# A change to a kernel

A Trainium2 kernel in raw Bass. Each change is traced through the code before it is run; then its result is given, and at the end why.

## The inputs

From the reference program:

~~~python
kernel_name = 'mk_macaron_d2_jaxref_r8_0cad33'
~~~

The reference program's inputs, by name, type and shape:

~~~text
L0_attn_x: float32 [4, 256, 512]
L0_attn_wq: float32 [512, 512]
L0_attn_wk: float32 [512, 128]
L0_attn_wv: float32 [512, 128]
L0_attn_wo: float32 [512, 512]
L0_ffn_gate_w: float32 [8, 512]
L0_ffn_base_w: float32 [512, 512]
L0_ffn_base_b: float32 [512]
L0_ffn_lora_A: float32 [8, 16, 512]
L0_ffn_lora_B: float32 [8, 512, 16]
L1_attn_in_proj_w: float32 [18560, 512]
L1_attn_conv_w: float32 [10240, 1, 4]
L1_attn_conv_b: float32 [10240]
L1_attn_dt_bias: float32 [128]
L1_attn_D: float32 [128]
L1_attn_norm_w: float32 [8192]
L1_attn_out_proj_w: float32 [512, 8192]
L1_ffn_W_gate: float32 [1376, 512]
L1_ffn_W_up: float32 [1376, 512]
L1_ffn_W_down: float32 [512, 1376]
~~~

## The kernel

This version passes the check below. Parts that the changes do not touch are left out, as marked.

~~~python
from contextlib import ExitStack
import numpy as np
import concourse.bass as bass
from concourse import mybir
ALU = mybir.AluOpType
ACT = mybir.ActivationFunctionType
F32 = mybir.dt.float32
F32R = mybir.dt.float32r
BF16 = mybir.dt.bfloat16
AX = mybir.AxisListType
P = 128
B, S, D = 4, 256, 512
KC = D // P
NT = B * S // P
# ... lines 15 to 17 left out
HALF0 = W0 // 2
NH, NKV, HD = 32, 8, 16
NQKV = (NH + 2 * NKV) * HD
F = 1376
NF = -(-F // P)
MH, MP, NG, NST = 128, 64, 8, 128
# ... lines 24 to 31 left out
PX, PBC = 7, 5
CP_BC = NG * TPG * PX
CP_DT = CP_BC + NG * 2 * PBC
CP_END = CP_DT + 1
def build(nc, x_in, w0_in, b0_in, lb_in, wqkv_in, wo_in, fa_in, fb_in, ma_in, mb_in, dtw_in, chp_in, cst_in, out):
    ctx = ExitStack()
    top = [-(-nc.sbuf_base // 64) * 64]
    def place(name, shape, dt, at=None):
        size = int(np.prod(shape[1:])) * (2 if dt == BF16 else 4)
        where = top[0] if at is None else at
        t = nc.alloc_sbuf_tensor_at(name, shape, dt, offset=where)
        if at is None:
            top[0] += -(-size // 32) * 32
        assert where + size <= nc.sbuf_usable_end, name
        return t
    x = place("x", [P, NT, D], F32)
    xTh = place("xTh", [P, KC, NT * P], F32R)
    xTl = place("xTl", [P, KC, NT * P], F32R)
# ... lines 50 to 56 left out
    slotA_at = top[0]
    wAh = place("wAh", [P, SLOTA, 512], F32R)
    wAl = place("wAl", [P, SLOTA, 512], F32R)
    slotB_at = top[0]
    wBh = place("wBh", [P, SLOTB, 512], F32R)
    wBl = place("wBl", [P, SLOTB, 512], F32R)
    rawA = place("rawA", [P, SLOTA, 512], F32, slotA_at + SLOTA * 512 * 4)
    rawB = place("rawB", [P, SLOTB, 512], F32, slotB_at + SLOTB * 512 * 4)
    region = top[0]
    wqh = place("wqh", [P, KC, NQKV], F32R, slotA_at)
# ... lines 67 to 72 stand in the diff
    negb = place("negb", [P, 4, P], BF16)
    w0h = place("w0h", [P, KC, W0], F32R)
    w0l = place("w0l", [P, KC, W0], F32R)
    lbh = place("lbh", [P, D], F32R)
    lbl = place("lbl", [P, D], F32R)
# ... lines 78 to 87 left out
    vv = place("vv", [P, NT, NKV, 3 * HD], F32)
    kT_at = top[0]
    kT = place("kT", [P, 2, NT * P], F32)
    kBD = [place("kBD0", [P, 2, 2, 4, 2 * P], F32R), place("kBD1", [P, 2, 2, 4, 2 * P], F32R, slotA_at)]
    w0raw = place("w0raw", [P, KC, W0], F32, kT_at)
    PS_SLOTS, RS = 5, 8
    pr_at = top[0]
    pr_a = place("pr_a", [P, 3, 2, 4, P], F32)
    pr_b = place("pr_b", [P, 2, 2, 4, P], F32, slotA_at + 16384)
    def probs(n):
# ... lines 98 to 103 stand in the diff
    def unit_heads(n, h):
        return range(4) if n % 16 < 8 else range(2 * h, 2 * h + 2)
    def second_halves(n):
        return 8 * (n // 16) + max(0, n % 16 - 7)
    LAG = 4
    wq_at = top[0]
    PT = place("PT", [P, 2, 4, 4, P], F32)
    wqraw = place("wqraw", [P, KC, NQKV], F32, wq_at)
    QK = (NH + NKV) * 2 * HD
    qk = place("qk", [P, 2, NH + NKV, 2 * HD], F32, pr_at)
# ... lines 114 to 121 stand in the diff
    top[0] = region
    gs = place("gs", [P, 2, 512], F32)
    hs = place("hs", [P, 2, 512], F32)
    hh = place("hh", [P, 2, 512], F32R)
    hl = place("hl", [P, 2, 512], F32R)
    top[0] = region
    dtt = place("dtt", [P, NT, MH], F32)
    ctok = place("ctok", [P, NT, MH], F32)
    wdt = place("wdt", [P, B, MH], F32)
    oacc_at = top[0]
    oacc = place("oacc", [P, NT, D], F32)
    csf = place("csf", [P, NT, P], F32, oacc_at)
    erow = place("erow", [P, B, P], F32, oacc_at + 4096)
# ... lines 135 to 139 left out
    cbO = place("cbO", [P, B, P], F32)
    xdt_at = top[0]
    xdt = place("xdt", [P, NT, P], F32)
    dA = place("dA", [P, NT, MH], F32, xdt_at)
    xo = place("xo", [P, B, P], F32)
    eb_at = top[0]
    eb = place("eb", [P, 2, 2, NT + B, P], F32)
    yT_at = top[0]
# ... lines 148 to 157 left out
    ps = ctx.enter_context(nc.psum_tensor("ps", [P, 8, 512], F32))
    scr = nc.dram_tensor("scr_decays", (MH, NT + B, P), F32, kind="Internal").ap()
# ... lines 160 to 168 left out
    w0_s = [sem(f"w0_loaded{kc}") for kc in range(KC)]
    lb_s, wq_s, wo_s, b0_s = (sem(n) for n in ("lb_loaded", "wqkv_loaded", "wo_loaded", "b0_loaded"))
    wres_hi, wres_lo = sem("resident_hi"), sem("resident_lo")
# ... lines 172 to 174 left out
    x_new = sem("x_tile_updated")
    ln_var, ln_rstd, ln_norm, ln_tp, ln_hi, ln_lo = (
        sem(n) for n in ("ln_variance", "ln_rstd", "ln_normalized", "ln_transposed", "ln_hi", "ln_lo"))
    dve_step = sem("dve_step")
    act_step = sem("act_step")
    l0_bias, l0_mm, l0_max, l0_exp, l0_lw = (sem(n) for n in ("l0_bias", "l0_products", "l0_max", "l0_exp", "l0_lw"))
    l0_lwt, l0_lwhi, l0_lwlo, l0_lora = (sem(n) for n in ("l0_lw_transposed", "l0_lw_hi", "l0_lw_lo", "l0_lora"))
    a_proj, a_v, a_rope, a_qkt, a_qt, a_kt = (
# ... lines 183 to 185 left out
    a_s, a_nm, a_exp, a_rc, a_p, a_tr, a_pt, a_pv, a_ohi, a_olo, a_o = (
        sem(n) for n in ("a_scores", "a_negmax", "a_exp", "a_recip", "a_probs", "a_probs_transposed", "a_probsT_ready",
# ... lines 188 to 217 left out
    XB = [0, 0, 8, 16, 24, 24 + NT * NG]
    A0M = 2 * 2 * NF
    A0G = A0M + 1
    NA_G = 2 + 2 * TPG
# ... lines 222 to 231 left out
    TBANK = YBANK
# ... lines 233 to 235 left out
    AHEAD = 4
    def ln_tile(k, t):
        return (k, t) if t < NT else (k + 1, t - NT)
# ... lines 239 to 280 left out
    def _(sp):
# ... lines 282 to 284 left out
        for kc in range(KC):
            sp.dma_start(w0raw[:, kc, :], w0_in[:, kc, :]).then_inc(w0_s[kc], 16)
# ... lines 287 to 293 left out
        def load_A(n, src, g=0, per=0):
# ... lines 295 to 303 left out
            sp.dma_start(rawA[:, slot, :], src).then_inc(rawA_s[slot], 16)
        def load_B(n, src, g=0, per=0):
# ... lines 306 to 312 left out
            sp.dma_start(rawB[:, slot, :], src).then_inc(rawB_s[slot], 16)
        def swiglu_loads(a0, b0, first):
            if first:
                sp.wait_ge(a_o, NT)
# ... lines 317 to 326 left out
        def mamba_A(i, g):
            src = ma_in[g * NA_G + i] if isinstance(g, int) else ma_in[bass.ds(g * NA_G + i, 1)].squeeze(0)
            load_A(A0G + i, src, g, NA_G)
        def mamba_B(i, g):
            src = mb_in[g * TPG + i] if isinstance(g, int) else mb_in[bass.ds(g * TPG + i, 1)].squeeze(0)
# ... lines 332 to 338 left out
        def step(v, g, last=False):
# ... lines 340 to 372 left out
        sp.dma_start(scr[:, NT:NT + B, :], erow[:, :, :]).then_inc(m_scr, 16)
# ... lines 374 to 382 left out
        for t in range(NT):
            sp.wait_ge(x_new, XB[5] + NT + t + 1)
# ... lines 385 to 387 left out
    def _(pool):
# ... lines 389 to 394 left out
        def split_lo(k, lo, raw, hi):
            pool.wait_ge(wres_hi, k + 1)
            nc.gpsimd.tensor_tensor(lo, raw, hi.bitcast(F32), ALU.subtract).then_inc(wres_lo, 1)
# ... lines 398 to 400 left out
        pool.wait_ge(w0_lo, KC)
# ... lines 402 to 405 left out
        def bias(i, k):
            for t in range(NT + AHEAD - 3):
                layer_rstd(*ln_tile(k, t + 3))
                if t < NT:
                    pool.wait_ge(ln_norm, 8 * k + t + 1)
                    pool.wait_ge(l0_lw, 8 * i + t + 1)
                    nc.gpsimd.tensor_tensor(x[:, t, :], x[:, t, :], bh[:, :], ALU.add).then_inc(l0_bias, 1)
# ... lines 413 to 436 left out
        for t in range(NT):
            if t == NT - 1:
                pool.wait_ge(a_proj, NT)
# ... lines 440 to 443 left out
            nc.gpsimd.tensor_tensor(qk[:, t % 2, 0:NH, HD:2 * HD].bitcast(F32R), qs[:, t % 2, :, :],
                                    qk[:, t % 2, 0:NH, 0:HD], ALU.subtract).then_inc(a_ql, 1)
# ... lines 446 to 499 left out
        def square(v, g, p):
            pool.wait_ge(m_yg, 2 * (g * TPG + v) + p + 1 + FREE)
            half = slice(512 * p, 512 * p + 512)
            y = gt[:, v % 2, half]
            if v == 0:
                pool.wait_ge(m_ss, g + FREE)
                nc.gpsimd.tensor_tensor(sq[:, half], y, y, ALU.mult).then_inc(m_sq, 1)
            else:
# ... lines 508 to 511 left out
                nc.gpsimd.tensor_tensor(sq[:, half], sq[:, half], sqt[:, :], ALU.add).then_inc(m_sq, 1)
# ... lines 513 to 516 left out
        def step(v, g, last=False, first=False):
# ... lines 518 to 529 left out
        def last_rstd(p):
            pool.wait_ge(m_var, NG + p + FREE)
            tiles = slice(4 * p, 4 * p + 4)
            nc.gpsimd.tensor_tensor(rstd[:, tiles], ss[:, tiles], cst[:, C_POW:C_POW + 4],
                                    ALU.pow).then_inc(m_rstd, 1)
        def finish():
            last_rstd(0)
            for t in range(AHEAD):
# ... lines 538 to 556 left out
    def _(act):
        def layer_hi(k, t, bank):
            act.wait_ge(ln_tp, 8 * k + t + 1)
            nc.scalar.activation(xTh[:, :, t * P:(t + 1) * P], ps[:, bank, :].rearrange("p (k t) -> p k t", k=KC),
                                 ACT.Copy).then_inc(ln_hi, 1)
        def normalise(k, t):
            a, n = t % 2, 8 * k + t
            act.wait_ge(ln_shift, SHIFTS[k] + t + 1)
            if n >= 2:
                act.wait_ge(ln_tp, n - 1)
            nc.scalar.activation(work[:, a, :], x[:, t, :], ACT.Identity, bias=bsh[:, a:a + 1],
                                 scale=brs[:, a:a + 1]).then_inc(ln_norm, 1)
        def w0_split(kc):
            act.wait_ge(w0_s[kc], 16)
            nc.scalar.activation(w0h[:, kc, :], w0raw[:, kc, :], ACT.Copy).then_inc(w0_hi, 1)
        def attention_constants():
            nc.scalar.activation(identb[:, :], ident, ACT.Copy).then_inc(act_step, 1)
            for j in range(4):
                nc.scalar.activation(negb[:, j, :], cst[:, C_NEG:C_NEG + P], ACT.Copy).then_inc(act_step, 1)
        w0_split(0)
        normalise(0, 0)
        w0_split(1)
        layer_hi(0, 0, 1)
        w0_split(2)
        w0_split(3)
        normalise(0, 1)
        act.wait_ge(lb_s, 16)
        nc.scalar.activation(lbh[:, :], lb_raw[:, :], ACT.Copy).then_inc(wres_hi, 1)
        def hi_A(n, g=0, per=0):
            act.wait_ge(rawA_s[n % SLOTA], g * (16 * per // SLOTA) + after_slot_fill(n, SLOTA))
            nc.scalar.activation(wAh[:, n % SLOTA, :], rawA[:, n % SLOTA, :], ACT.Copy).then_inc(A_hi, 1)
        def hi_B(n, g=0, per=0):
# ... lines 589 to 600 stand in the diff
                    n = 8 * i + t - 1
                    act.wait_ge(l0_lwt, n + 1)
                    if n >= 2:
                        act.wait_ge(l0_lora, n - 1)
                    nc.scalar.activation(lwTh[:, n % 2, :], ps[:, 0, 0:P], ACT.Copy).then_inc(l0_lwhi, 1)
                if 0 <= t < NT:
                    act.wait_ge(l0_max, 8 * i + t + 1)
                    nc.scalar.activation(e2[:, t % 2, :], v8[:, t % 2, 0:1], ACT.Exp, bias=v8[:, t % 2, 1:2],
# ... lines 609 to 611 left out
                if i == 0 and t == 2:
                    act.wait_ge(wq_s, 16)
                    nc.scalar.activation(wqh[:, :, :], wqraw[:, :, :], ACT.Copy).then_inc(wres_hi, 1)
                if i == 0 and t == 4:
                    act.wait_ge(wo_s, 16)
                    nc.scalar.activation(woh[:, :, :], worh[:, :, :], ACT.Copy).then_inc(wres_hi, 1)
# ... lines 618 to 622 left out
        def key_hi(b, j):
            rows = slice(32 * j, 32 * j + 32)
            act.wait_ge(a_kt, 2 * b + 2)
            act.wait_ge(pads, 2 + min(b, 1))
            if b >= 2:
                act.wait_ge(a_s, UNITS * (b - 1))
            nc.scalar.activation(kBD[b % 2][rows, 0, :, j, :], kT[rows, :, b * S:(b + 1) * S],
# ... lines 630 to 635 left out
                                     ACT.Copy).then_inc(a_qt, 1)
        for t in range(NT):
            if AHEAD <= t + 1 < NT:
                layer_hi(1, t + 1, 0)
# ... lines 640 to 646 stand in the diff
            act.wait_ge(a_rope, t + 1)
            if t >= 2:
                act.wait_ge(a_qkt, t - 1)
            nc.scalar.activation(qk[:, t % 2, 0:NH, 0:HD].bitcast(F32R), qs[:, t % 2, :, :],
# ... lines 651 to 653 left out
        def exps(n, h):
            m = unit(n, h)
            heads = unit_heads(n, h)
            wide = S if n % 16 >= 8 else P
            act.wait_ge(a_nm, m + 1)
# ... lines 659 to 665 stand in the diff
        for n in range(N + LAG + 2):
            n3 = n - LAG
            if 0 <= n3 < 16 * B and n3 % 16 >= 8:
                act.wait_ge(a_tr2, second_halves(n3))
                if n3 % 4 == 0:
# ... lines 671 to 682 stand in the diff
                b, s = n // 16, n % 16
                if n == 2:
                    act.wait_ge(a_qkt, NT - 1)
                elif n == 3:
# ... lines 687 to 695 left out
                if b + 1 < B and 3 <= s < 7:
                    key_hi(b + 1, s - 3)
        experts(1, 2)
        def swiglu(i, k, a0, b0):
            steps = ln_steps(i, k)
            for s in range(2 * NF):
# ... lines 702 to 711 left out
                if s in steps:
                    layer_hi(*steps[s], 2 - 2 * (n % 2))
# ... lines 714 to 728 left out
        def fetch_starts(to, g, n):
            heads = slice(2 * TPG * g, 2 * TPG * g + n) if isinstance(g, int) else bass.ds(g * (2 * TPG), n)
            nc.scalar.activation(to[:, :, :], ctok[:, :, heads], ACT.Copy).then_inc(m_par, 1)
        def param(slot, tile, which):
            at = TPG * PX + tile * PBC + which if tile < 2 else (tile - 2) // 2 * PX + which
            return gpar[:, slot, at:at + 1]
        def conv_start(g, c, slot):
# ... lines 736 to 739 left out
            elif n == 5:
# ... lines 741 to 744 left out
        def conv_silu(g, c):
            tile, half = c // 2, slice(512 * (c % 2), 512 * (c % 2) + 512)
            act.wait_ge(m_tap, 3 * conv_index(g, c) + 3)
            if tile < 2:
                dst = (bT, cT)[tile][:, half]
                if not (isinstance(g, int) and g == 0):
                    act.wait_ge(m_cb, g * B)
# ... lines 752 to 777 left out
        def decay_exp(v, g, p):
            act.wait_ge(m_neg, 2 * (g * TPG + v) + p + 1)
            e = eb[:, v % 2, :, 4 * p:4 * p + 4, :].rearrange("p h t q -> p h (t q)")
            nc.scalar.activation(e, e, ACT.Exp, scale=-1.0).then_inc(m_exp, 1)
        def y_hi(g, v, p):
# ... lines 783 to 785 left out
            half = slice(512 * p, 512 * p + 512)
            nc.scalar.activation(yTh[:, v % 2, half], gt[:, v % 2, half], ACT.Copy,
                                 scale=param(0, 2 + 2 * v, 6)).then_inc(m_yhi, 1)
        def step(v, g, last=False, first=False):
# ... lines 790 to 865 left out
        def dt_act(p, i):
# ... lines 867 to 875 left out
            elif i == 2:
                nc.scalar.activation(dts[:, 2, cols], dts[:, 1, cols], ACT.Exp, scale=-1.0).then_inc(m_dts, 1)
# ... lines 878 to 896 left out
        def end_decays():
            act.wait_ge(m_ends, 2)
            nc.scalar.activation(wdt[:, :, :], wdt[:, :, :], ACT.Exp).then_inc(m_u, 1)
# ... lines 900 to 954 left out
        nc.scalar.activation(erow[:, :, :], csf[:, 1:NT:2, :], ACT.Exp).then_inc(m_erow, 1)
# ... lines 956 to 969 left out
    def _(dve):
# ... lines 971 to 975 left out
        def layer_stats(k, t):
            s = t % 2
            if k == 0:
                dve.wait_ge(x_in_s[t], 16)
            else:
                dve.wait_ge(x_new, XB[k] + t + 1)
            link(nc.vector.bn_stats(bst[:, s, :], x[:, t, :]))
            link(nc.vector.bn_aggr(bmv[:, s, :], bst[:, s, :]))
            nc.vector.tensor_scalar(brs[:, s:s + 1], bmv[:, s, 1:2], EPS, None, ALU.add).then_inc(ln_var, 1)
        def layer_norm(k, t):
# ... lines 986 to 989 left out
            nc.vector.tensor_scalar(work[:, s, :], x[:, t, :], bmv[:, s, 0:1], brs[:, s:s + 1],
                                    ALU.subtract, ALU.mult).then_inc(ln_norm, 1)
        def shift(k, t):
            a, n = t % 2, 8 * k + t
            dve.wait_ge(ln_rstd, n + 1)
            if n >= 2:
                dve.wait_ge(ln_norm, n - 1)
            nc.vector.tensor_scalar(bsh[:, a:a + 1], bmv[:, a, 0:1], brs[:, a:a + 1], -1.0, ALU.mult,
                                    ALU.mult).then_inc(ln_shift, 1)
        def layer_lo(k, t, bank):
            dve.wait_ge(ln_hi, 8 * k + t + 1)
            cols = slice(t * P, (t + 1) * P)
            nc.vector.tensor_tensor(xTl[:, :, cols], ps[:, bank, :].rearrange("p (k t) -> p k t", k=KC),
                                    xTh[:, :, cols].bitcast(F32), ALU.subtract).then_inc(ln_lo, 1)
        def layer(k, first, end, bank, update=None):
            for t in range(first, end + 2):
                if update and t < NT:
                    update(t)
                if t < NT:
                    layer_stats(k, t)
                if first <= t - 1 < NT:
# ... lines 1011 to 1027 stand in the diff
                layer_lo(0, 0, 1)
                w0_rest(2)
# ... lines 1030 to 1046 stand in the diff
                    m = t - 2
                    dve.wait_ge(l0_lora, 8 * i + m + 1)
                    dve.wait_ge(l0_bias, 8 * i + m + 1)
                    nc.vector.scalar_tensor_tensor(out=x[:, m, 0:HALF0], in0=ps[:, 2 + m % 3, 0:HALF0], scalar=0.5,
                                                   in1=x[:, m, 0:HALF0], op0=ALU.mult, op1=ALU.add)
                    nc.vector.scalar_tensor_tensor(out=x[:, m, HALF0:D], in0=ps[:, 5 + m % 3, 0:D - HALF0], scalar=0.5,
                                                   in1=x[:, m, HALF0:D], op0=ALU.mult,
                                                   op1=ALU.add).then_inc(x_new, 1)
# ... lines 1055 to 1059 left out
                if 0 <= t < NT:
                    s, bank = t % 2, 5 + t % 3
                    logits = ps[:, bank, W0 - E - HALF0:W0 - HALF0]
                    dve.wait_ge(l0_mm, 8 * i + t + 1)
# ... lines 1064 to 1070 left out
                    nc.vector.tensor_scalar(dn[:, s, 0:1], e2[:, s, :], 1.0, 0.5, ALU.add, ALU.mult)
# ... lines 1072 to 1074 left out
                    link(nc.vector.tensor_tensor(oh[:, s, 2, :], oh[:, s, 0, :], oh[:, s, 1, :], ALU.add))
                    if 8 * i + t >= 2:
                        dve.wait_ge(l0_lwt, 8 * i + t - 1)
                    nc.vector.scalar_tensor_tensor(
                        out=lw[:, s, :].rearrange("p (e r) -> p e r", e=E),
                        in0=ps[:, bank, D - HALF0:D - HALF0 + E * R].rearrange("p (e r) -> p e r", e=E),
# ... lines 1081 to 1084 left out
        def rope(t):
            dve.wait_ge(a_proj, t + 1)
            if t >= 1:
                dve.wait_ge(a_rope, t)
            if t >= 2:
                dve.wait_ge(a_qkt, t - 1)
                dve.wait_ge(a_ql, t - 1)
            c = t % 2
            cos, sin = (cst[:, at + HD * c:at + HD * (c + 1)] for at in (C_COS, C_SIN))
# ... lines 1094 to 1100 stand in the diff
                    last = nc.vector.tensor_tensor(
                        rs[:, h0:h0 + nh, 8 * o:8 * o + 8], src[:, :, 8 - 8 * o:16 - 8 * o],
                        sin[:, 8 * o:8 * o + 8].unsqueeze(1).to_broadcast([P, nh, 8]), ALU.mult)
            link(last)
            nc.vector.tensor_tensor(qs[:, t % 2, 0:24, :], qs[:, t % 2, 0:24, :], rs[:, 0:24, :], ALU.add)
            nc.vector.tensor_tensor(qs[:, t % 2, 24:32, :], rk[:, 0:8, :], rs[:, 24:32, :], ALU.add)
            nc.vector.tensor_tensor(qk[:, t % 2, NH:NH + NKV, :].rearrange("p h (w d) -> p h w d", w=2),
                                    rk[:, 8:16, :].unsqueeze(2).to_broadcast([P, NKV, 2, HD]),
                                    rs[:, 32:40, :].unsqueeze(2).to_broadcast([P, NKV, 2, HD]),
                                    ALU.add).then_inc(a_rope, 1)
        def attention():
            dve.wait_ge(wres_lo, 9)
            dve.wait_ge(ln_norm, 8 + AHEAD)
            layer_stats(1, AHEAD)
            layer_norm(1, AHEAD)
            layer_stats(1, AHEAD + 1)
            def keys(t):
                dve.wait_ge(a_qkt, t + 1)
                nc.vector.tensor_scalar(kT[:, :, t * P:(t + 1) * P], ps[:, 1, 0:256].rearrange("p (a t) -> p a t", a=2),
                                        HD ** -0.5, None, ALU.mult).then_inc(a_kt, 1)
            def negated_max(n, h):
# ... lines 1122 to 1128 stand in the diff
                    layer_lo(1, t + 1, 0)
                if AHEAD + 2 <= t + 3 < NT:
                    layer_stats(1, t + 3)
                if AHEAD + 1 <= t + 2 < NT:
                    layer_norm(1, t + 2)
# ... lines 1134 to 1136 left out
            N = 16 * B
            for n in range(N + LAG + 4):
                if n < N:
                    negated_max(n, 0)
                if 0 <= n - LAG < N:
                    n3 = n - LAG
# ... lines 1143 to 1147 left out
                if n < N and n % 16 >= 8:
                    negated_max(n, 1)
                if 0 <= n - 1 < N:
                    n1 = n - 1
                    dve.wait_ge(a_exp, unit(n1, 1 if n1 % 16 >= 8 else 0) + 1)
                    if n1 >= RS:
                        dve.wait_ge(a_p, n1 - RS + 1)
                    nc.vector.reciprocal(rc[:, n1 % RS, :], sm[:, n1 % RS, :]).then_inc(a_rc, 1)
                if n == 3:
                    keys(NT - 1)
# ... lines 1158 to 1170 stand in the diff
            steps = ln_steps(i, k)
            if i == 0:
                dve.wait_ge(ln_norm, 8 * k + AHEAD)
                layer_stats(k, AHEAD)
                layer_norm(k, AHEAD)
                layer_stats(k, AHEAD + 1)
            for s in range(2 * NF):
                n = 2 * NF * i + s
                if i == 1 and s == 1:
                    for t in range(AHEAD + 2, NT):
# ... lines 1181 to 1187 left out
                if s in steps:
                    layer_lo(*steps[s], 2 - 2 * (n % 2))
# ... lines 1190 to 1192 left out
                if s in steps:
# ... lines 1194 to 1196 left out
                    if t % 4 < 2:
                        layer_stats(kn, t + 2)
                if s == NF and i == 0:
                    layer_stats(k + 1, 0)
                    layer_norm(k + 1, 0)
                    layer_stats(k + 1, 1)
                if s % NF == NF - 1 and (i, s) != (0, 2 * NF - 1):
                    dve.wait_ge(m_out, DN[i] + s + 1)
                    for q in range(4):
                        t = 4 * (s // NF) + q
                        nc.vector.scalar_tensor_tensor(out=x[:, t, :], in0=ps[:, 4 + q, :], scalar=0.5, in1=x[:, t, :],
                                                       op0=ALU.mult, op1=ALU.add).then_inc(x_new, 1)
        def param(g, tile, which):
            if tile < 2:
                at = CP_BC + tile * PBC + which
                per = 2 * PBC
            else:
                at = (tile - 2) // 2 * PX + which
                per = TPG * PX
            if isinstance(g, int):
                at = at + g * per
                return chp[:, at:at + 1]
            return chp[:, bass.ds(g * per + at, 1)]
        def taps(g, c, which=(1, 2, 3)):
            n = conv_index(g, c)
            acc = conv_acc(g, c).rearrange("p (b l) -> p b l", b=2)
            src = ps[:, chunk_bank(g, c), :].rearrange("p (b l) -> p b l", b=2)
            for j in which:
# ... lines 1225 to 1228 left out
                nc.vector.scalar_tensor_tensor(out=acc[:, :, j:S], in0=src[:, :, 0:S - j],
                                               scalar=param(g, c // 2, 3 - j), in1=acc[:, :, j:S],
                                               op0=ALU.mult, op1=ALU.add).then_inc(m_tap, 1)
        def mask_cb(g, b):
            bank = CBANK[b % 2]
            dve.wait_ge(m_cb, B * g + b + 1)
# ... lines 1235 to 1237 left out
        def scale_x(v, g, p):
            k = g * TPG + v
            dve.wait_ge(m_tr, 2 * k + p + 1)
            h = slice(2 * k, 2 * k + 2) if isinstance(g, int) else bass.ds(2 * k, 2)
            src = ps[:, TBANK[p], :].rearrange("p (t h d) -> p t h d", t=4, h=2)
# ... lines 1243 to 1247 left out
        def decay_off(v, g, p):
# ... lines 1249 to 1257 left out
            if v == 0:
                dve.wait_ge(m_cbm, B * (g + 1))
# ... lines 1260 to 1267 left out
        def skip(g, v, p):
            k = 2 * (g * TPG + v) + p
            half = slice(512 * p, 512 * p + 512)
            dve.wait_ge(m_y, k + 1 + FREE)
            nc.vector.scalar_tensor_tensor(out=xc[:, v % 2, half], in0=xc[:, v % 2, half],
                                           scalar=param(g, 2 + 2 * v, 5), in1=ps[:, YBANK[p], :], op0=ALU.mult,
                                           op1=ALU.add).then_inc(m_yx, 1)
        def gate(g, v, p):
            k = 2 * (g * TPG + v) + p
            half = slice(512 * p, 512 * p + 512)
# ... lines 1278 to 1281 left out
        def y_lo(g, v, p):
            half = slice(512 * p, 512 * p + 512)
# ... lines 1284 to 1287 left out
        def update(g, t):
# ... lines 1289 to 1291 left out
            nc.vector.scalar_tensor_tensor(out=x[:, t, :], in0=oacc[:, t, :], scalar=rstd[:, t:t + 1],
                                           in1=x[:, t, :], op0=ALU.mult, op1=ALU.add).then_inc(x_new, 1)
        def evacuate(v, g, t):
# ... lines 1295 to 1297 left out
            if j == 0:
                if not (isinstance(g, int) and g == 0):
                    update(g - 1, t)
                    dve.wait_ge(x_new, g * NT + XB[4] + t + 1)
                nc.vector.tensor_copy(oacc[:, t, :], ps[:, OBANK[t % 3], :]).then_inc(m_osum, 1)
            else:
                dve.wait_ge(m_osum, 32 * g + done - 8 + FREE)
                nc.vector.tensor_tensor(oacc[:, t, :], ps[:, OBANK[t % 3], :], oacc[:, t, :],
                                        ALU.add).then_inc(m_osum, 1)
        def mean_square(g, bank):
            dve.wait_ge(m_ss, g + 1 + FREE)
            nc.vector.tensor_scalar(ss[:, :], ps[:, bank, 0:NT], 1.0 / GROUP, EPS, ALU.mult,
                                    ALU.add).then_inc(m_var, 1)
        def last_mean_square(p):
            dve.wait_ge(m_ss, NG + p + FREE)
            nc.vector.tensor_scalar(ss[:, 4 * p:4 * p + 4], ps[:, SBANK[p], 0:4], 1.0 / GROUP, EPS, ALU.mult,
                                    ALU.add).then_inc(m_var, 1)
        def last_evacuate(t):
# ... lines 1316 to 1318 left out
            nc.vector.tensor_tensor(oacc[:, t, :], ps[:, FBANK[t], :], oacc[:, t, :], ALU.add).then_inc(m_osum, 1)
        def finish():
# ... lines 1321 to 1328 left out
            for t in range(AHEAD):
# ... lines 1330 to 1333 left out
                if t >= 2:
                    dve.wait_ge(ln_norm, 8 * 5 + t - 1)
# ... lines 1336 to 1346 left out
            dve.wait_ge(ln_norm, 8 * 5 + AHEAD)
# ... lines 1348 to 1353 left out
        def step(v, g, last=False, first=False):
# ... lines 1355 to 1408 left out
        def add_down(t):
            nc.vector.scalar_tensor_tensor(out=x[:, t, :], in0=ps[:, t, :], scalar=0.5, in1=x[:, t, :],
                                           op0=ALU.mult, op1=ALU.add).then_inc(x_new, 1)
# ... lines 1412 to 1446 left out
        layer_lo(4, 7, 5)
# ... lines 1448 to 1456 left out
        for b in range(B):
# ... lines 1458 to 1484 left out
    def _(pe):
        def mm(o, l, r, start, end, **kw):
            return nc.tensor.matmul(o, l, r, start=start, stop=end, **kw)
        def product(o, lh, ll, rh, rl, start=True, end=True, **kw):
            passes = [(a, b) for l, r in ((lh, rh), (lh, rl), (ll, rh)) for a, b in zip(l, r)]
            for n, (a, b) in enumerate(passes):
                last = mm(o, a, b, start and n == 0, end and n == len(passes) - 1, **kw)
            return last
        def layer_transpose(k, t, bank, single):
            pe.wait_ge(ln_norm, 8 * k + t + 1)
            need = 8 * k + t + (0 if single else -1)
            if need >= 1:
                pe.wait_ge(ln_lo, need)
            for kc in range(KC):
                last = nc.tensor.transpose(ps[:, bank, kc * P:(kc + 1) * P], work[:, t % 2, kc * P:(kc + 1) * P], ident)
            last.then_inc(ln_tp, 1)
        def xT(t):
            cols = slice(t * P, (t + 1) * P)
            return [xTh[:, kc, cols] for kc in range(KC)], [xTl[:, kc, cols] for kc in range(KC)]
        def experts(i, k):
            def lora(m):
                n = 8 * i + m
                pe.wait_ge(l0_lwlo, n + 1)
                if n == 0:
                    pe.wait_ge(wres_lo, 1)
                for q, (a, w) in enumerate(((lwTh, lbh), (lwTh, lbl), (lwTl, lbh))):
                    mm(ps[:, 2 + m % 3, 0:HALF0], a[:, n % 2, :], w[:, 0:HALF0], False, q == 2, skip_group_check=True)
                    last = mm(ps[:, 5 + m % 3, 0:D - HALF0], a[:, n % 2, :], w[:, HALF0:D], False, q == 2,
                              skip_group_check=True)
                last.then_inc(l0_lora, 1)
            def weighted(m):
                n = 8 * i + m
# ... lines 1517 to 1524 stand in the diff
                if 0 <= t < NT:
                    if early:
                        pe.wait_ge(ln_hi, 1)
                    else:
                        pe.wait_ge(ln_lo, 8 * k + t + 1)
                    if t >= 3:
                        pe.wait_ge(x_new, XB[k] + 8 * (k > 0) + t - 2)
                    xh, xl = xT(t)
                    passes = [(a, w, kc) for a, w in ((xh, w0h), (xh, w0l), (xl, w0h)) for kc in range(KC)]
                    for n, (a, w, kc) in enumerate(passes):
                        if early and n < KC:
                            pe.wait_ge(w0_hi, kc + 1)
                        elif early and n < 2 * KC:
                            pe.wait_ge(w0_lo, kc + 1)
                        elif early and n == 2 * KC:
                            pe.wait_ge(ln_lo, 1)
                        if early and n == 2 * KC:
                            layer_transpose(k, 1, 1, True)
# ... lines 1543 to 1545 left out
                            weighted(t - 1)
                        for half in range(2):
                            last = mm(ps[:, (2, 5)[half] + t % 3, 0:HALF0], a[kc],
                                      w[:, kc, half * HALF0:(half + 1) * HALF0], n == 0, n == len(passes) - 1)
                    last.then_inc(l0_mm, 1)
# ... lines 1551 to 1558 stand in the diff
            pe.wait_ge(wres_lo, 9)
            pe.wait_ge(act_step, 5)
            pe.wait_ge(x_new, XB[1] + NT)
            def head_transposes(t):
                pe.wait_ge(a_rope, t + 1)
# ... lines 1564 to 1567 left out
                for m in range(10):
                    bank, at = ((6 + m // 4), m % 4) if m < 8 else (1, m - 8)
                    last = nc.tensor.transpose(ps[:, bank, at * P:(at + 1) * P],
# ... lines 1571 to 1573 left out
            def scores(n, h):
                b, s = n // 16, n % 16
                qc, tt, r = s // 8, s // 4 % 2, s % 4
                m = unit(n, h)
                if m >= 4:
# ... lines 1579 to 1585 stand in the diff
                    last = mm(to, q, kBD[b % 2][:, 1, tt, :, 0:P], False, True)
# ... lines 1587 to 1594 stand in the diff
                    last = nc.tensor.transpose(ps[:, 6 + kc, j * P:(j + 1) * P], probs(n)[:, kc, j, :], ident)
                last.then_inc((a_tr, a_tr2)[kc], 1)
# ... lines 1597 to 1612 stand in the diff
            for n in range(N + LAG + 3):
                if n < N:
                    b, s = n // 16, n % 16
                    if s == 0:
# ... lines 1617 to 1621 left out
                    elif n == 2:
# ... lines 1623 to 1627 left out
                if n == LAG:
                    pe.wait_ge(a_qt, 2 * NT)
                    pe.wait_ge(a_kt, NT)
                if n >= LAG + 1 and (n - LAG - 1) % 4 == 3 and n - LAG - 1 < N:
                    u = (n - LAG - 1) // 4
# ... lines 1633 to 1636 left out
                    if u >= 1:
                        pe.wait_ge(a_olo, u)
                    terms = [(kc, par) for kc in range(qc + 1) for par in range(2)]
                    for q, (kc, par) in enumerate(terms):
                        for j in range(4):
                            cols = slice(HD, 3 * HD) if par == 0 else slice(0, 2 * HD)
                            last = mm(ps[32 * j:32 * j + 32, 1, 0:256], vv[:, 2 * b + kc, 4 * tt + j, cols],
                                      PT[:, kc, par:4:2, j, :], q == 0, q == len(terms) - 1,
                                      tile_position=(0, 32 * j))
                    last.then_inc(a_pv, 1)
                n3 = n - LAG
                if 0 <= n3 < N:
# ... lines 1649 to 1651 left out
                    prob_transposes(n3, 0)
                if n < N and n % 16 >= 8:
                    scores(n, 1)
                if 0 <= n3 < N and n3 % 16 >= 8:
# ... lines 1656 to 1669 stand in the diff
            s = n % SLOTA
            v = [w[:, s, :].rearrange("p (k c) -> p k c", k=KC) for w in (wAh, wAl)]
            return [v[0][:, kc, :] for kc in range(KC)], [v[1][:, kc, :] for kc in range(KC)]
        def swiglu(i, k, a0, b0):
# ... lines 1674 to 1677 left out
            else:
                pe.wait_ge(x_new, XB[k] + NT)
            for s in range(2 * NF + 1):
                n = 2 * NF * i + s
                if s < 2 * NF:
                    half = s // NF
                    if s % NF == 0:
                        pe.wait_ge(ln_lo, 8 * k + 4 + 4 * half)
                    if s - 1 in steps:
                        kn, t = steps[s - 1]
                        pe.wait_ge(ln_lo, 8 * kn + t + 1)
                    if n >= 2:
                        pe.wait_ge(f_h, n - 1)
                    for u in range(2):
# ... lines 1692 to 1694 left out
                        cols = slice(512 * half, 512 * half + 512)
                        last = product(ps[:, 2 * (n % 2) + u, :], wh, wl, [xTh[:, kc, cols] for kc in range(KC)],
                                       [xTl[:, kc, cols] for kc in range(KC)])
                        last.then_inc(f_gu, 1)
                if s in steps:
                    pe.wait_ge(f_g, n)
                    layer_transpose(*steps[s], 2 - 2 * (n % 2), True)
                if s == 2 * NF and i == 0:
                    chunk(0, 0)
                if s >= 1:
                    m = s - 1
                    nb = b0 + m
                    if m % NF == 0 and (m > 0):
                        pe.wait_ge(x_new, XB[k] + 8 + 4)
# ... lines 1709 to 1711 left out
                    for q in range(4):
                        cols = slice(q * P, (q + 1) * P)
                        last = product(ps[:, 4 + q, :], [hh[:, slot, cols]], [hl[:, slot, cols]],
# ... lines 1715 to 1717 left out
        def in_chunk(g, c):
            tile, half = c // 2, c % 2
            n = A0G + tile
            pe.wait_ge(A_lo, g * NA_G + n + 1)
            if g == 0 and c < 8:
# ... lines 1723 to 1725 left out
                elif c == 2:
                    pe.wait_ge(f_g, 2 * NF)
                elif c == 6:
                    pe.wait_ge(m_dts, 1)
                elif c % 2:
                    pe.wait_ge(ln_lo, 40)
# ... lines 1732 to 1748 left out
        def bc(g, b):
            bank = CBANK[b % 2]
            if b >= 2:
                pe.wait_ge(m_cbm, B * g + b - 1)
# ... lines 1753 to 1758 left out
            mm(ps[:, bank, 256:384], bT[:, o + P:o + S], cT[:, o + P:o + S], True, True).then_inc(m_cb, 1)
# ... lines 1760 to 1787 left out
        def out_products(v, g, half):
# ... lines 1789 to 1792 left out
            pe.wait_ge(m_ylo, 2 * k + half + 1 + FREE)
            for t in range(4 * half, 4 * half + 4):
                if t == 0:
                    pe.wait_ge(m_osum, 32 * g + 8 * j - 1 + FREE)
                elif t in (1, 2):
# ... lines 1798 to 1800 left out
                    if v == TPG - 1:
                        pe.wait_ge(m_cbm, B * (g + 2))
# ... lines 1803 to 1815 left out
        def step(v, g, last=False, first=False):
# ... lines 1817 to 1893 left out
        def dt_product(p):
            wh, wl = wA(A0M)
            cols = slice(512 * p, 512 * p + 512)
            product(ps[:, (3, 6)[p], :], wh, wl, [xTh[:, kc, cols] for kc in range(KC)],
                    [xTl[:, kc, cols] for kc in range(KC)]).then_inc(m_dtp, 1)
# ... lines 1899 to 1934 left out
        pe.wait_ge(x_new, XB[4] + NT)
        pe.wait_ge(ln_lo, 40)
# ... lines 1937 to 1987 left out
def kernel(**inputs):
# ... lines 1989 to 2001 left out
    heads = [(4 * t + j) * 4 + r for t in range(2) for r in range(4) for j in range(4)]
# ... lines 2003 to 2042 left out
~~~

## The check

Each version is built for the chip and then run in the instruction-level simulator with its race detector on. The run must end, and the outputs must be finite and agree with the reference within bounds. A version can fail by a data race, a semaphore race, a deadlock, NaN or inf, wrong values, a read of memory that it has not written, or a refusal by the build. The simulator fills memory that was never written with NaN and refuses most reads of bytes that still belong to an earlier tile. The race detector takes semaphore waits and drains, with what follows from them, as order. Queue order serves between TensorE's matmuls and transposes, except in the row-tile case below; on another engine it does not order a compute instruction's write after an earlier compute instruction's read, whatever the distance. It also counts as data races, when nothing orders them, two engines on one PSUM bank and 32-partition quadrant, reads included; two matmuls from different row tiles of one tiling mode into one bank and quadrant; and two Pool instructions in which different Q7 cores both read or both write the same 16 partitions, the cores being counted from each operand's start partition. A wait on an engine's compute instruction covers its earlier compute instructions. Most reads of SBUF or PSUM bytes last written under another tensor's name are refused, padding included.

## Change 1, to the kernel above

~~~diff
--- before.py
+++ after.py
@@ -67,6 +67,7 @@
     wql = place("wql", [P, KC, NQKV], F32R, slotA_at + KC * NQKV * 4)
     woh = place("woh", [P, KC, D], F32R, slotB_at)
     wol = place("wol", [P, KC, D], F32R, slotB_at + KC * D * 4)
+    oT_at = top[0]
     worh = place("wo_raw", [P, KC, D], F32)
     lb_raw = place("lb_raw", [P, D], F32)
     identb = place("identb", [P, P], BF16)
@@ -98,6 +99,19 @@
         k = n % PS_SLOTS
         return pr_b[:, k] if k < 2 else pr_a[:, k - 2]
     UNITS = 24
+    PROJ = 10
+    def proj_piece(n):
+        t = (n - LAG - PROJ) // 8
+        k = (n - LAG - PROJ) % 8
+        if t < 0 or t >= NT or k >= 6 or (t == NT - 1 and k > 0):
+            return None
+        return t, range(12) if t == NT - 1 else range(2 * k, 2 * k + 2)
+    def score_bank(m):
+        return 2 + (m + 2) % 4
+    def proj_bank(t, m):
+        return (4, 7)[m] if t == 0 else 2 + 2 * ((t + 1) % 2) + m
+    def head_bank(k, t):
+        return 3 + t if k == 2 and t < 2 else 1
     def unit(n, h=0):
         b, s = n // 16, n % 16
         return UNITS * b + (s if s < 8 else 8 + 2 * (s - 8) + h)
@@ -114,8 +128,8 @@
     qs = place("qs", [P, 2, NH, HD], F32, pr_at + 2 * QK * 4)
     rs = place("rs", [P, NH + NKV, HD], F32, pr_at + 2 * QK * 4 + 2 * NH * HD * 4)
     rk = place("rk", [P, NH // 2, HD], F32, pr_at + 2 * QK * 4 + (3 * NH + NKV) * HD * 4)
-    oTh = place("oTh", [P, 4, P], F32R)
-    oTl = place("oTl", [P, 4, P], F32R)
+    oTh = place("oTh", [P, 8, P], F32R, oT_at)
+    oTl = place("oTl", [P, 8, P], F32R, oT_at + 8 * P * 4)
     nm = place("nm", [P, 4, 4], F32)
     sm = place("sm", [P, RS, 4], F32)
     rc = place("rc", [P, RS, 4], F32)
@@ -589,12 +603,8 @@
             act.wait_ge(rawB_s[n % SLOTB], g * (16 * per // SLOTB) + after_slot_fill(n, SLOTB))
             nc.scalar.activation(wBh[:, n % SLOTB, :], rawB[:, n % SLOTB, :], ACT.Copy).then_inc(B_hi, 1)
         def experts(i, k):
-            if i == 1:
-                normalise(k, 0)
-                normalise(k, 1)
-                layer_hi(k, 0, 1)
             for t in range(NT + AHEAD - 1):
-                layer_hi(*ln_tile(k, t + 1), 1)
+                layer_hi(*ln_tile(k, t + 1), head_bank(k, t + 1))
                 if t + 2 < NT + AHEAD:
                     normalise(*ln_tile(k, t + 2))
                 if 0 <= t - 1 < NT:
@@ -640,7 +650,7 @@
             act.wait_ge(a_proj, t + 1)
             act.wait_ge(pads, 1)
             nc.scalar.activation(vv[:, t, :, HD:2 * HD],
-                                 ps[:, 3 + 2 * (t % 2), 256:384].rearrange("p (h d) -> p h d", d=HD),
+                                 ps[:, proj_bank(t, 1), 256:384].rearrange("p (h d) -> p h d", d=HD),
                                  ACT.Copy).then_inc(a_v, 1)
             if t >= 1:
                 queries(t - 1)
@@ -659,7 +669,7 @@
             for i, j in enumerate(heads):
                 last = nc.scalar.activation(
                     probs(n)[:, 0:wide // P, j, :],
-                    ps[:, 2 + m % 4, i * wide:(i + 1) * wide].rearrange("p (c k) -> p c k", k=P), ACT.Exp,
+                    ps[:, score_bank(m), i * wide:(i + 1) * wide].rearrange("p (c k) -> p c k", k=P), ACT.Exp,
                     bias=nm[:, m % 4, i:i + 1], accum_out=sm[:, n % RS, j:j + 1])
             last.then_inc(a_exp, 1)
         N = 16 * B
@@ -671,12 +681,18 @@
                     act.wait_ge(a_pv, n3 // 4)
                 nc.scalar.activation(PT[:, 1, n3 % 4, :, :], ps[:, 7, :].rearrange("p (j q) -> p j q", j=4),
                                      ACT.Copy).then_inc(a_pt2, 1)
+            if n == N + 2:
+                normalise(2, 0)
+            elif n == N + 3:
+                normalise(2, 1)
+            elif n == N + 4:
+                layer_hi(2, 0, head_bank(2, 0))
             if n >= LAG + 2 and (n - LAG - 2) % 4 == 3:
                 u = (n - LAG - 2) // 4
                 act.wait_ge(a_pv, u + 1)
-                if u >= 2:
-                    act.wait_ge(a_o, u // 2)
-                nc.scalar.activation(oTh[:, 2 * (u % 2):2 * (u % 2) + 2, :],
+                if u >= 4:
+                    act.wait_ge(a_o, u // 2 - 1)
+                nc.scalar.activation(oTh[:, 2 * (u % 4):2 * (u % 4) + 2, :],
                                      ps[:, 1, 0:256].rearrange("p (k t) -> p k t", k=2),
                                      ACT.Copy).then_inc(a_ohi, 1)
             if n < 16 * B:
@@ -1011,17 +1027,20 @@
                     layer_norm(k, t - 1)
                 if t - 2 >= first:
                     layer_lo(k, t - 2, bank + t % 2)
+        def statistics(k, t):
+            if 8 * k + t >= 2:
+                dve.wait_ge(ln_norm, 8 * k + t - 1)
+            layer_stats(k, t)
+        def add_attention(t):
+            dve.wait_ge(a_o, t + 1)
+            nc.vector.tensor_tensor(x[:, t, :], ps[:, 0, :], x[:, t, :], ALU.add).then_inc(x_new, 1)
         def experts(i, k):
             def w0_rest(kc):
                 dve.wait_ge(w0_hi, kc + 1)
                 nc.vector.tensor_tensor(w0l[:, kc, :], w0raw[:, kc, :], w0h[:, kc, :].bitcast(F32),
                                         ALU.subtract).then_inc(w0_lo, 1)
-            def statistics(k, t):
-                if 8 * k + t >= 2:
-                    dve.wait_ge(ln_norm, 8 * k + t - 1)
-                layer_stats(k, t)
-            statistics(k, 0)
             if i == 0:
+                statistics(k, 0)
                 shift(0, 0)
                 w0_rest(0)
                 w0_rest(1)
@@ -1030,17 +1049,13 @@
                 statistics(0, 1)
                 w0_rest(3)
                 shift(0, 1)
-            else:
-                statistics(k, 1)
-                shift(k, 0)
-                shift(k, 1)
-            statistics(k, 2)
-            if i == 1:
-                layer_lo(k, 0, 1)
+                statistics(k, 2)
             for t in range(NT + AHEAD - 1):
+                if i == 1 and t == 1:
+                    add_attention(NT - 1)
                 if t + 2 < NT + AHEAD:
                     shift(*ln_tile(k, t + 2))
-                layer_lo(*ln_tile(k, t + 1), 1)
+                layer_lo(*ln_tile(k, t + 1), head_bank(k, t + 1))
                 if t + 3 < NT + AHEAD:
                     statistics(*ln_tile(k, t + 3))
                 if 0 <= t - 2 < NT:
@@ -1094,7 +1109,7 @@
             for m, (h0, nh) in enumerate(((0, 24), (24, 16))):
                 if m == 1:
                     dve.wait_ge(a_v, t + 1)
-                src = ps[:, 2 + 2 * (t % 2) + m, 0:nh * HD].rearrange("p (h d) -> p h d", d=HD)
+                src = ps[:, proj_bank(t, m), 0:nh * HD].rearrange("p (h d) -> p h d", d=HD)
                 t1 = qs[:, t % 2, 0:24, :] if m == 0 else rk[:, :, :]
                 nc.vector.tensor_tensor(t1, src, cos.unsqueeze(1).to_broadcast([P, nh, HD]), ALU.mult)
                 for o in range(2):
@@ -1122,7 +1137,8 @@
                 m = unit(n, h)
                 heads = len(unit_heads(n, h))
                 dve.wait_ge(a_s, m + 1)
-                nc.vector.tensor_reduce(nm[:, m % 4, 0:heads], ps[:, 2 + m % 4, :].rearrange("p (j k) -> p j k", j=heads),
+                nc.vector.tensor_reduce(nm[:, m % 4, 0:heads],
+                                        ps[:, score_bank(m), :].rearrange("p (j k) -> p j k", j=heads),
                                         op=ALU.max, axis=AX.X, negate=True).then_inc(a_nm, 1)
             for t in range(NT):
                 if AHEAD <= t + 1 < NT:
@@ -1158,13 +1174,23 @@
                 if n >= LAG + 2 and (n - LAG - 2) % 4 == 3:
                     u = (n - LAG - 2) // 4
                     dve.wait_ge(a_ohi, u + 1)
-                    at = 2 * (u % 2)
+                    at = 2 * (u % 4)
                     nc.vector.tensor_tensor(oTl[:, at:at + 2, :], ps[:, 1, 0:256].rearrange("p (k t) -> p k t", k=2),
                                             oTh[:, at:at + 2, :].bitcast(F32), ALU.subtract).then_inc(a_olo, 1)
-                if n >= LAG + 4 and (n - LAG - 4) % 8 == 7:
-                    t = (n - LAG - 4) // 8
-                    dve.wait_ge(a_o, t + 1)
-                    nc.vector.tensor_tensor(x[:, t, :], ps[:, 0, :], x[:, t, :], ALU.add).then_inc(x_new, 1)
+                t = (n - LAG - PROJ - 6) // 8
+                if (n - LAG - PROJ - 6) % 8 == 0 and 0 <= t < NT - 1:
+                    add_attention(t)
+                if n == N:
+                    statistics(2, 0)
+                elif n == N + 1:
+                    statistics(2, 1)
+                elif n == N + 2:
+                    shift(2, 0)
+                    shift(2, 1)
+                elif n == N + 3:
+                    statistics(2, 2)
+                elif n == N + LAG + 3:
+                    layer_lo(2, 0, head_bank(2, 0))
         attention()
         experts(1, 2)
         def swiglu(i, k):
@@ -1517,8 +1543,10 @@
                 pe.wait_ge(l0_lw, n + 1)
                 if n >= 1:
                     pe.wait_ge(l0_lwlo, n)
+                if n == NT:
+                    pe.wait_ge(x_new, XB[2] + NT)
                 nc.tensor.transpose(ps[:, 0, 0:P], lw[:, n % 2, :], ident).then_inc(l0_lwt, 1)
-            for t in range(-1, NT + AHEAD - 1):
+            for t in range(-1 if i == 0 else 1, NT + AHEAD - 1):
                 early = i == 0 and t == 0
                 if t + 1 < NT + AHEAD and not early:
                     layer_transpose(*ln_tile(k, t + 1), 1, True)
@@ -1551,8 +1579,28 @@
                 elif t == NT:
                     lora(t - 2)
                     weighted(t - 1)
+                    if i == 0:
+                        pe.wait_ge(wres_lo, 6)
+                        pe.wait_ge(x_new, XB[k] + 6)
+                        project(0)
                 elif t == NT + 1:
                     lora(t - 2)
+        def project(t):
+            pe.wait_ge(ln_lo, 8 + t + 1)
+            xh, xl = xT(t)
+            for m in range(2):
+                w = slice(384 * m, 384 * m + 384)
+                last = product(ps[:, proj_bank(t, m), 0:384], xh, xl, [wqh[:, kc, w] for kc in range(KC)],
+                               [wql[:, kc, w] for kc in range(KC)])
+            last.then_inc(a_proj, 1)
+        def first_expert_tile(k):
+            pe.wait_ge(ln_lo, 8 * k + 1)
+            xh, xl = xT(0)
+            for half in range(2):
+                w = slice(half * HALF0, (half + 1) * HALF0)
+                last = product(ps[:, (2, 5)[half], 0:HALF0], xh, xl, [w0h[:, kc, w] for kc in range(KC)],
+                               [w0l[:, kc, w] for kc in range(KC)])
+            last.then_inc(l0_mm, 1)
         pe.wait_ge(cst_in_s, 16)
         experts(0, 0)
         def attention():
@@ -1579,7 +1627,7 @@
                     pe.wait_ge(a_exp, m - 3)
                 t = 2 * b + qc
                 q = (xTh, xTl)[tt][:, r, t * P:(t + 1) * P]
-                to = ps[:, 2 + m % 4, :]
+                to = ps[:, score_bank(m), :]
                 if qc == 0:
                     mm(to, identb[:, :], negb[:, :, :].rearrange("p j k -> p (j k)"), True, False)
                     mm(to, q, kBD[b % 2][:, 0, tt, :, 0:P], False, False)
@@ -1587,8 +1635,9 @@
                 else:
                     hi, lo = (kBD[b % 2][:, z, tt, 2 * h:2 * h + 2, :].rearrange("p j k -> p (j k)") for z in range(2))
                     mm(to, q, hi, True, False)
-                    mm(to.rearrange("p (j k) -> p j k", j=2)[:, :, P:S], identb[:, :], negb[:, 0:2, :], False, False)
-                    last = mm(to, q, lo, False, True)
+                    mm(to, q, lo, False, True)
+                    last = mm(to.rearrange("p (j k) -> p j k", j=2)[:, :, P:S], identb[:, :], negb[:, 0:2, :], False, True,
+                              skip_group_check=True)
                 last.then_inc(a_s, 1)
             def prob_transposes(n, kc):
                 for j in range(4):
@@ -1597,16 +1646,11 @@
             for t in range(NT):
                 if AHEAD <= t + 1 < NT:
                     layer_transpose(1, t + 1, 0, True)
-                pe.wait_ge(ln_lo, 8 + t + 1)
                 if t >= 2:
                     pe.wait_ge(a_rope, t - 1)
                     pe.wait_ge(a_v, t - 1)
-                xh, xl = xT(t)
-                for m in range(2):
-                    w = slice(384 * m, 384 * m + 384)
-                    last = product(ps[:, 2 + 2 * (t % 2) + m, 0:384], xh, xl, [wqh[:, kc, w] for kc in range(KC)],
-                                   [wql[:, kc, w] for kc in range(KC)])
-                last.then_inc(a_proj, 1)
+                if t >= 1:
+                    project(t)
                 if t >= 1:
                     head_transposes(t - 1)
             N = 16 * B
@@ -1656,14 +1700,24 @@
                     if n3 > 8:
                         pe.wait_ge(a_pt2, second_halves(n3) - 1)
                     prob_transposes(n3, 1)
-                if n >= LAG + 3 and (n - LAG - 3) % 8 == 7:
-                    t = (n - LAG - 3) // 8
-                    pe.wait_ge(a_olo, 2 * t + 2)
-                    if t >= 1:
-                        pe.wait_ge(x_new, XB[2] + t)
-                    ts = range(4)
-                    product(ps[:, 0, :], [oTh[:, q, :] for q in ts], [oTl[:, q, :] for q in ts],
-                            [woh[:, q, :] for q in ts], [wol[:, q, :] for q in ts]).then_inc(a_o, 1)
+                if n == N + 3:
+                    pe.wait_ge(a_exp, UNITS * B)
+                    layer_transpose(2, 0, head_bank(2, 0), True)
+                elif n == N + 5:
+                    layer_transpose(2, 1, head_bank(2, 1), False)
+                    first_expert_tile(2)
+                if proj_piece(n):
+                    t, passes = proj_piece(n)
+                    if passes[0] == 0:
+                        pe.wait_ge(a_olo, 2 * t + 2)
+                        if t >= 1:
+                            pe.wait_ge(x_new, XB[2] + t)
+                    for q in passes:
+                        c = 4 * (t % 2) + q % 4
+                        last = mm(ps[:, 0, :], (oTh, oTh, oTl)[q // 4][:, c, :], (woh, wol, woh)[q // 4][:, q % 4, :],
+                                  q == 0, q == 11)
+                    if passes[-1] == 11:
+                        last.then_inc(a_o, 1)
         attention()
         experts(1, 2)
         def wA(n):
~~~

### Trace

1. Hunks in order:
- Adds `oT_at`.
- Adds helpers: `PROJ`, `proj_piece`, `score_bank`, `proj_bank`, `head_bank`.
- `oTh`/`oTl` grow to 8 slots, on `worh`'s bytes.
- ACT `experts` loses its i == 1 prologue and uses `head_bank`.
- ACT `a_v` and `exps` use the new banks.
- ACT attention gains `normalise(2,0)`, `normalise(2,1)`, `layer_hi(2,0)`. `oTh` slots become u % 4.
- DVE: `statistics`/`add_attention` hoisted, i == 1 prologue removed, `add_attention(7)` moved to experts t == 1, new banks, k = 2 head work in attention.
- PE: `weighted` waits `x_new`, the loop starts at 1 for i = 1, `project(0)` moves into experts, the mask matmul is reordered, the output product is cut into pieces, and `first_expert_tile` runs in attention.

2. Space. `worh` takes 4*512*4 = 8192 bytes. `oTh` takes 8*128*4 = 4096 and `oTl` 4096 after it, so they cover `worh` exactly and `top[0]` shrinks by 4096. Can `oTh` overwrite `wo_raw` too early? Its first write is ACT n = 9 after `a_pv` 1. PE passed `pe.wait_ge(wres_lo, 9)` before that, and `wres_lo` follows the subtract of `worh`. DVE also waits `wres_lo` 9. Closed.

3. Slots. Unit u writes 2*(u%4), and tile t reads 4*(t%2)+q%4. For u = 4 the wait is `a_o` 1, and slots 0-1 belonged to t = 0. For u = 6 it is `a_o` 2, and slots 4-5 belonged to t = 1. For u = 14 it is 6, with slots from t = 5. `oTl` follows `a_ohi`, so it inherits the wait. Reads come after `a_olo` 2t+2.

4. Pieces. t = 0 runs at n = 14..19, two passes each. t = 6 runs at 62..67. t = 7 runs all 12 at n = 70, the last trip of `range(N + LAG + 3)` = 71. `a_o` therefore reaches 8. The operand table is oTh·woh, oTh·wol, oTl·woh, as before. Bank 0 stays in one group, because nothing else on PE writes bank 0 then. DVE `add_attention(t)` runs at n = 20+8t, so t = 6 is at 68, needing `a_o` 7 from PE n = 67. PE's t = 1 piece at n = 22 waits `x_new` 9, from DVE n = 20.

5. `project(0)` runs at experts t = 8 into banks 4 and 7. Experts last used these at m = 5 (2+5%3 = 4, 5+2 = 7). `x_new` 6 follows DVE's final reads of both. `ln_lo` 9 comes from DVE t = 7, which needs PE's transpose of (1,0) at t = 7. Is `wres_lo` 6 enough for `wql`? The Pool lines that order the nine increments are left out. One for `lb` and four each for `wql` and `wol` would make nine, but which of them 6 covers cannot be confirmed. Pool's bias loop needs nothing that PE issues after `project(0)`: its last rstd, (1,3), needs DVE t = 8, which needs `lora(6)` and the transpose (1,1), both issued earlier.

6. Projection banks: t = 1 gives 2,3; t = 2 gives 4,5; t = 7 gives 2,3. Bank 4 at t = 2 waits `a_rope` 1 and `a_v` 1. Banks 2,3 at t = 1 follow `x_new` XB[1]+8. Does `head_transposes(0)` into bank 7 hit projection 0? It waits `a_rope` 1, and `rope(0)` waited `a_v` 1, so both readers are done. `score_bank(0..3)` = 4,5,2,3: shifted by two just as the projections are, so the old pairing of tiles 6 and 7 with units 0-1 and 2-3 is preserved.

7. Mask reorder. `hi` starts, `lo` accumulates with end True over the whole bank, then the mask adds to columns P:S with start False. The `has_written` bits are set, so by the Trainium skill's PSUM page it accumulates. `skip_group_check` covers the closed group. `a_s` sits on the last matmul.

8. k = 2 head, traced for a cycle:
- DVE n = 64, 65: statistics (2,0), (2,1), with `ln_norm` 15, 16 and `x_new` 9, 10.
- DVE n = 66: both shifts, needing Pool's rstd 17 and 18; those Pool call sites are left out, and the removed block needed the same counts.
- ACT n = 66, 67: normalise; `ln_tp` 15, 16 are already there.
- PE n = 67: `a_exp` 96, then transpose into bank 3 after `ln_norm` 17.
- ACT n = 68: `layer_hi`, `ln_tp` 17.
- DVE n = 67: statistics(2,2) after `ln_norm` 17, so slot 0 is free.
- DVE n = 71: `layer_lo(2,0)`, last trip of range 72.
- PE n = 69: transpose (2,1) into bank 4, then `ln_lo` 17.

DVE n = 69 needs `a_ohi` 16, hence ACT n = 69 and `a_pv` 16 from PE n = 68. Nothing on DVE through n = 71 needs PE n = 70. No cycle.

9. Memory in that head. Tile 0 of `xTh` also held queries for scores, but all scores precede `a_exp` 96, which precedes the transpose. Banks 2-5 were read by exps and, through `a_nm`, by the maxima; all are covered by 96. The first expert tile uses 2 and 5, leaving 3 and 4 for the transposes.

10. Experts i = 1. ACT and DVE at t = 0 take (2,1) from bank 4, matching PE. PE starts at t = 1 with (2,2) in bank 1, after `a_olo` 16 at n = 70. Expert t = 1 writes banks 3, 6 after `ln_lo` 18. t = 2 writes 4, 7 after `ln_lo` 19, so both transposes have been read. `weighted(0)` writes bank 0 after `x_new` 16, which `add_attention(7)` gives at DVE t = 1, before any expert update at t = 2. `l0_lw` 9 comes from DVE t = 0, which precedes this. Statistics of (2,7) run at t = 4. `l0_mm` still counts 9 at the first tile.

11. Removed waits: the old `ln_lo` and bank waits reappear in `project`, and the shift/statistics order is kept. `gs` at `region` now overlaps `oTh` as well as `worh`; PE's reads end at `a_o` 8, on which DVE and SP wait.

12. The riskiest new access is `project(0)` into banks 4 and 7 inside the expert loop, closed by `pe.wait_ge(x_new, XB[k] + 6)`. The `wql` count and step 8's rstd calls remain unseen. No printed line leads to a failure, so the forecast is a pass.

Verdict before the run: it passes the check (chance of passing: 86 in 100).

### Result

The version passed the check. It also gave the right result on a Trainium2 chip.

## Why change 1 passed

A near version failed with a data race:

~~~text
PsumBankConflict: PSUM bank conflict (core 0): PE WRITE(ps) and the earlier DVE READ(ps) both use PSUM bank 0, partitions 0-31, and nothing orders them: the earlier instruction is DVE instruction #534 and engine PE is only synchronized with DVE instructions through #533.
Prior Instruction I-9173 : DVE TensorTensor wait:S[a_out_projected]>=8 out=[dt.float32@x_49_set+3584:[[4096, 128], [1, 512]]] in=[dt.float32@ps_set:[[4096, 128], [1, 512]], dt.float32@x_49_set+3584:[[4096, 128], [1, 512]]] op=AluOpType.add  update:S[x_tile_updated]++1
[cut]
~~~

From that version to this one:

~~~diff
--- before.py
+++ after.py
@@ -1544,4 +1544,6 @@
                 if n >= 1:
                     pe.wait_ge(l0_lwlo, n)
+                if n == NT:
+                    pe.wait_ge(x_new, XB[2] + NT)
                 nc.tensor.transpose(ps[:, 0, 0:P], lw[:, n % 2, :], ident).then_inc(l0_lwt, 1)
             for t in range(-1 if i == 0 else 1, NT + AHEAD - 1):
~~~

The place where it could most easily have broken is PSUM bank 0 at the seam between attention and the second `experts` call.

Before, the last residual add ran inside DVE's attention loop, so the wait on `l0_lw` in `weighted` covered it. Now `add_attention(NT - 1)` runs at `t == 1` of DVE's `experts(1, 2)`, after the DVE work of `t == 0` has raised `l0_lw` to 9. It reads `ps[:, 0, :]`. At PE's `t == 1`, `weighted(0)` writes `ps[:, 0, 0:P]`, and its `l0_lw` wait reaches only the instruction before the add.

The near version shows this exactly. DVE instruction #534, waiting `a_out_projected` >= 8, reads bank 0, while PE is synchronized only through #533. Here `if n == NT:` adds `pe.wait_ge(x_new, XB[2] + NT)`, which is 8 + 8 = 16. The add itself raises `x_new` to 16, so its read is finished before the transpose. DVE adds at the start of its `t == 1` and needs only `a_o` 8, which PE issued in attention, so the wait closes no cycle.

The deciding rule is in the check and in the message: two engines on one bank and quadrant need an order. The PSUM page of the Trainium skill gives the same hazard for the chip.

The trace in hindsight. The forecast was right. Step 10 decided it: `weighted(0)` writes bank 0 only after `x_new` 16, which `add_attention(7)` supplies at DVE `t == 1`, and `l0_lw` 9 comes earlier, at `t == 0`. The near version confirms that the `l0_lw` wait alone stops one instruction short.

One clause of step 11 is inexact, without effect on the verdict: only the `ln_lo` wait moved into `project`, while the bank waits on `a_rope` and `a_v` stay in PE's attention loop and `project(0)` has its `x_new` wait before the call. The other steps hold. Step 5 rested on left-out Pool lines for the count of `wres_lo` needed by `wql`, and step 8 on the left-out rstd calls; the pass settles both for the simulator, and the chip run gave the right result. Step 12 named `project(0)` as the riskiest access, while the near version's failure lay at the bank step 10 had closed.

To carry over. When a change moves a PSUM read later on its engine, past the increment that the next writer of that bank waits on, check that the writer also waits on an increment of the moved read or of a later compute instruction of that engine, or is ordered after the read in another way.
